# A change to a kernel

A Trainium2 kernel in raw Bass. Each change is traced through the code before it is run; then its result is given, and at the end why.

## The inputs

From the reference program:

~~~python
kernel_name = 'mk_cond_resid_d2_seqx_r2_5c0246'
~~~

The reference program's inputs, by name, type and shape:

~~~text
x: float32 [64, 128, 512]
cond_1024: float32 [64, 512]
L0_cond_W_f: float32 [512, 512]
L0_cond_b_f: float32 [512]
L0_cond_W_i: float32 [512, 512]
L0_cond_b_i: float32 [512]
L0_cond_W_h: float32 [512, 512]
L0_cond_b_h: float32 [512]
L1_cond_W_z: float32 [512, 512]
L1_cond_U_z: float32 [512, 512]
L1_cond_C_z: float32 [512, 512]
L1_cond_b_z: float32 [512]
L1_cond_W_r: float32 [512, 512]
L1_cond_U_r: float32 [512, 512]
L1_cond_C_r: float32 [512, 512]
L1_cond_b_r: float32 [512]
L1_cond_W: float32 [512, 512]
L1_cond_U: float32 [512, 512]
L1_cond_C: float32 [512, 512]
L1_cond_b: float32 [512]
~~~

## The kernel

This version passes the check below. Parts that the changes do not touch are left out, as marked.

~~~python
from contextlib import ExitStack
import concourse.bass as bass
from concourse import mybir
F32 = mybir.dt.float32
F32R = mybir.dt.float32r
F16 = mybir.dt.float16
BF16 = mybir.dt.bfloat16
I32 = mybir.dt.int32
ALU = mybir.AluOpType
ACT = mybir.ActivationFunctionType
AX = mybir.AxisListType
P = 128
KT = 4
B = 64
T = 128
NCH = 16
BC = B // NCH
TC = T // NCH
# ... lines 19 to 24 left out
WIDE = 3
EARLY = NCH - 2
LOOK = 4
LAST_LOOK = 9
PARTS = TC // 2
WARM = 14
# ... lines 31 to 37 stand in the diff
def build(nc, x, cond, w1, b1, w2, u2, c2, b2, out):
    ctx = ExitStack()
    with ctx:
        def sb(name, n, dt=F32):
            return ctx.enter_context(nc.sbuf_tensor(name, [P, n], dt))
        def sem(name):
            return ctx.enter_context(nc.semaphore(name))
        x1d = nc.dram_tensor("x1_scratch", [P, KT, NCH, BC * T], F32, kind="Internal").ap()
# ... lines 46 to 56 left out
        AR = sb("AR", 16768)
# ... lines 58 to 78 left out
        sw_from = [AR[:, 6144:8192], over("SWfrom", xs_at + 24576, 2048), AR[:, 6144:8192]]
# ... lines 80 to 82 left out
        TA, TB = (Lb[:, i * 512:(i + 1) * 512].rearrange("p (k n) -> p k n", k=2) for i in range(2))
        DV = AR[:, 16384:16768].rearrange("p (g e b) -> p g e b", g=3, e=2)
# ... lines 85 to 95 left out
        hn, Hst = two_each[0:2], two_each[2:4]
        xbuf = [raw01[:, 2048:4096], ST[:, 0:2048], raw01[:, 0:2048]]
        HL, RL = (sb(n, 2 * KT * B, F16)[:, :].rearrange("p (e s b) -> p e s b", e=KT, s=2) for n in ("HL", "RL"))
        hhi, hlo, rhi, rlo = HL[:, :, 0], HL[:, :, 1], RL[:, :, 0], RL[:, :, 1]
# ... lines 100 to 121 left out
        def by_k(a):
            return a.rearrange("p (k n) -> p k n", k=KT)
# ... lines 124 to 155 left out
        d_x1r = [sem(f"d_x1r_{i}") for i in range(4)]
        d_out = [sem(f"d_out_{i}") for i in range(4)]
        d_last = {tt: sem(f"d_last_{tt}") for tt in LAST}
# ... lines 159 to 177 left out
        s_x1hi, s_x1lo = sem("x1hi"), sem("x1lo")
        s_prj, s_xp = sem("prj"), sem("xp")
        d_sw, s_sws, s_swhi, s_swlo = [sem(f"d_sw_{i}") for i in range(3)], sem("sw_sums"), sem("sw_hi"), sem("sw_lo")
        s_xs, s_ux1, s_dv = sem("x1_sums"), sem("ux1"), sem("dv")
        s_xa, s_prev, s_predv = sem("xp_by_act"), sem("v_in_bank"), sem("dv_in_bank")
        s_R, s_Z, s_C = sem("R"), sem("Z"), sem("C")
        s_rh, s_pr, s_zh, s_pz, s_ch, s_pc = (sem(n) for n in ("r_high", "prer_", "z_high", "prez_", "c_high", "preh_"))
        s_r, s_rhi, s_rf, s_rlo = (sem(n) for n in ("r", "rhi", "rf_", "rlo"))
        s_zc, s_z, s_zch, s_hh, s_t1 = (sem(n) for n in ("zc_", "z", "zch", "hh", "t1_"))
        s_hhi, s_H, s_hlo, s_hn, s_y = (sem(n) for n in ("hhi", "H", "hlo", "hn_", "y"))
# ... lines 188 to 214 left out
        R, C, Z, PB = (0, 1), (2, 3), 4, (5, 6, 7)
        def by_seven(j):
            return QUICK <= j < NCH - 1
        turns = []
# ... lines 219 to 223 left out
        def products_of(i):
            return 3 * KT * (KT if turns[i][0] == NCH - 1 else 1)
        def of_seven(i, *ms):
            return 0 <= i < len(turns) and by_seven(turns[i][0]) and turns[i][2] in ms
        def turns_of(j):
            return [i for i in range(len(turns)) if turns[i][0] == j]
        def by_act(i):
            return of_seven(i, 0, 4)
        xp_count, xa_count = [], []
        for i in range(len(turns)):
            xp_count.append((xp_count[-1] if i else 0) + (0 if by_act(i) else 2 if turns[i][0] == NCH - 1 else 1))
            xa_count.append((xa_count[-1] if i else 0) + by_act(i))
        def preloads(i, m):
            return sum(of_seven(n, m) for n in range(i + 1))
        def bank_ready(i):
            if of_seven(i, 1):
                return s_prev, preloads(i, 1)
            if of_seven(i, 3):
                return s_predv, preloads(i, 3)
            return (s_xa, xa_count[i - 3]) if by_act(i - 3) else (s_xp, xp_count[i - 3])
        def fills_of_step(t):
            j, tt = divmod(t, TC)
            if j < NCH - 2:
                todo = [(i, n) for i in turns_of(j + 1) for n in range(products_of(i))]
                return todo[len(todo) * tt // TC:len(todo) * (tt + 1) // TC]
            todo = [(i, n) for i in turns_of(NCH - 1) for n in range(products_of(i))]
            i, n = t - TC * (NCH - 2), 2 * TC - 2
            return todo[len(todo) * i // n:len(todo) * (i + 1) // n] if i < n else []
        def look(t):
            j = t // TC
            return LAST_LOOK if j >= NCH - 2 else 2 * LOOK if by_seven(j + 1) else LOOK
        def complete(items):
            return [i for i, n in items if n == products_of(i) - 1]
        def done_first(t):
            return complete(fills_of_step(t)[:look(t)]) if t >= 0 else []
        def done_second(t):
            return complete(fills_of_step(t)[look(t):]) if t >= 0 else []
        def xp_ready(t, g):
            j, tt = divmod(t, TC)
            if j < NCH - 1:
                return xp_count[turn(j, g, TURNS - 1 if by_seven(j) else KT - 1)]
# ... lines 265 to 276 stand in the diff
        def raw_rows(j, e, a, b):
            return raw[j % 4].rearrange("p (e n t) -> p e n t", e=KT, t=TC)[:, e, a * BC:b * BC]
        def by_step(a, n):
            return a.rearrange("p (n t) -> p t n", n=n)
        def chunks(j):
            return slice(0, CE * TC if j < 2 else 512)
# ... lines 283 to 287 left out
        def blocks_of(j, m):
            y, z = XB[j % 2].rearrange("p h k (u n) -> p h k u n", u=2), XT[j % 2]
            return {0: (TB, z[:, :, 0]), 1: (x1_block(j, 0, 0), y[:, :, 0:2, 0]), 2: (TB, y[:, :, 0:2, 1]), 3: (TA, z[:, :, 1]),
                    4: (x1_block(j, 1, 0), y[:, :, 2:4, 0]), 5: (x1_block(j, 1, 1), y[:, :, 2:4, 1]), 6: (TA, z[:, :, 2])}[m]
        def x1_block(j, kk, half):
            return raw[j % 4].rearrange("p (k n t) -> p k t n", k=KT, t=TC)[:, 2 * kk:2 * kk + 2, 4 * half:4 * half + 4]
        def by_4(a):
            return a.rearrange("p (t n) -> p t n", t=TC // 2)
        def by_k4(a):
            return a.rearrange("p k (t n) -> p k t n", t=TC // 2)
# ... lines 298 to 306 left out
        def two(a, h):
            return a[:, 2 * h:2 * h + 2]
        block = ctx.enter_context(nc.Block())
        @block.sync
        def _(sp):
            def load_w1(i):
                g, half = W1_ORDER[i]
                sp.dma_start(half256(stage_k(g), half), half256(by_k(staged[g]), half)).then_inc(d_w1[i], 16)
# ... lines 315 to 333 left out
            for q in range(NQ):
# ... lines 335 to 342 left out
                if q == 2 * WIDE:
                    sp.wait_ge(s_mm[2], 4 * WIDE)
                    for g in C_ORDER:
                        sp.dma_start(CW[:, g], by_k(staged[C_STAGE[g]])).then_inc(d_stage[C_STAGE[g]], 16)
# ... lines 347 to 365 left out
            def load_x1(j, i):
                e, a = i // 2, i % 2 * (NCH // 2)
                sp.dma_start(raw_rows(j, e, a, a + NCH // 2), x1_rows(j, e, a, a + NCH // 2)).then_inc(d_x1r[j % 4], 16)
            def load_sw(i):
                sp.dma_start(sw_from[i], staged[(WR, WZ, WH)[i]]).then_inc(d_sw[i], 16)
            for i in range(PIECES):
                load_x1(2, i)
            sp.wait_ge(s_mm[2], 4 * NCH)
            load_sw(0)
            load_sw(1)
            for j in range(NCH):
                for tt in range(TC):
                    if j + 3 < NCH:
                        if tt:
                            sp.wait_ge(s_y, TC * j + tt)
                        load_x1(j + 3, tt)
                    if j == 1 and tt == TC - 2:
                        sp.wait_ge(s_swlo, KT)
                        load_sw(2)
                if j < NCH - 1:
                    sp.wait_ge(s_y, TC * (j + 1))
                    sp.dma_start(out[j], raw[j % 4]).then_inc(d_out[j % 4], 16)
                    if j + 4 < NCH:
                        sp.wait_ge(d_out[j % 4], 16 * (j // 4 + 1))
                else:
                    for i, tt in enumerate(LAST):
                        a = LAST[i - 1] + 1 if i else 0
                        sp.wait_ge(s_y, TC * j + tt + 1)
                        sp.dma_start(out[j].rearrange("p (t n) -> p t n", t=TC)[:, a:tt + 1],
                                     YL[:, a:tt + 1].rearrange("p t e b -> p t (e b)")).then_inc(d_last[tt], 16)
            for j in range(NCH - 5, NCH - 1):
                sp.wait_ge(d_out[j % 4], 16 * (j // 4 + 1))
            for tt in LAST:
                sp.wait_ge(d_last[tt], 16)
        @block.scalar
        def _(act):
            def w1_hi(i):
                g, half = W1_ORDER[i]
                act.wait_ge(d_w1[i], 16)
                act.activation(half256(W[:, g, 0], half), half256(stage_k(g), half), ACT.Copy).then_inc(s_w1hi, 1)
            w1_hi(0)
            for i, k in enumerate((0, 2)):
                act.wait_ge(d_x0[i], 16)
                act.activation(XS[:, 0, 0, k:k + 2], by_k(xbuf[0])[:, k:k + 2], ACT.Copy).then_inc(s_x0hi, 1)
            for i in range(1, 6):
                w1_hi(i)
            def x_hi(c):
# ... lines 413 to 415 left out
                if c < WIDE:
                    act.activation(XS[:, c % 2, 0], by_k(xbuf[c % 3]), ACT.Copy).then_inc(s_xhi, 1)
                    return
                act.wait_ge(s_up, scaled(XS0 + c))
                act.activation(XH[c % 2][:, 0], by_k(xbuf[c % 3]), ACT.Copy, scale=up[:, scale(XS0 + c)]).then_inc(s_xhi, 1)
            def w1_magnitudes(g):
                act.activation(WH1[:, g, 0], stage_k(g), ACT.Abs, accum_out=mx[:, scale(W1S + g)]).then_inc(s_maxw, 1)
            def w1x_hi(i):
                g = W1_SPLIT[i]
                act.wait_ge(s_up, scaled(W1S + g))
                act.activation(WH1[:, g, 0], stage_k(g), ACT.Copy, scale=up[:, scale(W1S + g)]).then_inc(s_w1xhi, 1)
# ... lines 427 to 431 left out
            def split_hi(r, half):
                k = slice(2 * half, 2 * half + 2)
                act.wait_ge(s_up, scaled(r))
                act.activation(split_place(r)[:, 0, k], stage_k(SPLIT[r])[:, k], ACT.Copy, scale=up[:, scale(r)]).then_inc(s_shi, 1)
            def early_hi():
# ... lines 437 to 439 left out
                for e in range(KT):
                    v, high = x1_split(0, 0, e)
                    act.activation(high, v, ACT.Copy, scale=up[:, scale(X1)]).then_inc(s_ehi, 1)
            def x1_hi(j, i):
                if i == 0:
                    act.wait_ge(*((d_x1r[j % 4], 16 * PIECES * ((j + 2) // 4)) if j > 1 else (d_early[1], 16 * KT)))
                    if j == 1:
                        act.wait_ge(s_mm[2], 4 * (NCH - 1))
                    elif j == 2:
                        act.wait_ge(s_pb, 3)
                    else:
                        act.wait_ge(s_prj, turns_of(j - 2)[-1] + 1)
                if by_seven(j):
                    m = BLOCKS[i]
                    if m in SUM_ORDER:
                        act.wait_ge(s_xs, summed(j, m))
                    v, halves = blocks_of(j, m)
                    if m in SUM_ORDER:
                        act.activation(halves[:, 0], v, ACT.Copy, scale=up[:, scale(X1)]).then_inc(s_x1hi, 1)
                        return
                    for k in range(2):
                        op = act.activation(by_4(halves[:, 0, k]), v[:, k], ACT.Copy, scale=up[:, scale(X1)])
                    op.then_inc(s_x1hi, 1)
                    return
                v, high = x1_split(j, 0, i)
                act.activation(high, v, ACT.Copy, scale=up[:, scale(X1)]).then_inc(s_x1hi, 1)
            def sw_hi(i, k):
                act.wait_ge(s_sws, 4 * (i + 1))
                act.activation(SW[i][:, 0, k], by_k(sw_from[i])[:, k], ACT.Copy, scale=up[:, scale(i)]).then_inc(s_swhi, 1)
            def put(i, v, done):
                g = turns[i][1]
                gi = W2_ORDER.index(g)
                act.activation(ps[PB[i % 3]][:, :].rearrange("p (e t n) -> p e t n", e=2, t=TC // 2),
                               v.unsqueeze(2).to_broadcast([P, 2, TC // 2, B]), ACT.Copy, scale=ux1[:, gi:gi + 1]).then_inc(done, 1)
            def put_v(i):
                act.wait_ge(s_ux1, 1)
                act.wait_ge(s_xp, xp_count[i - 3])
                put(i, V[:, turns[i][1], 0:2], s_prev)
            def take(i):
                j, g, m = turns[i]
                gi = W2_ORDER.index(g)
                act.wait_ge(s_prj, i + 1)
                if m == 4:
                    act.activation(xp_block(j, g, 0, 0), by_e(ps[PB[i % 3]][:, :]), ACT.Copy, scale=dx1[:, gi:gi + 1]).then_inc(s_xa, 1)
                    return
                if of_seven(i - 1, 6):
                    act.wait_ge(s_xp, xp_count[i - 1])
# ... lines 487 to 494 stand in the diff
                    e = n % KT
                    if n == 0:
                        act.wait_ge(d_b1, 16)
                    c = q // 2
                    back = [dx[:, c, g:g + 1] if c >= WIDE else 1.0 for g in range(2)]
# ... lines 500 to 516 left out
            def exps(q):
# ... lines 518 to 521 left out
                act.activation(Eb.rearrange("p (s t) -> p s t", t=T), Ls[:, :, 1:T + 1], ACT.Exp).then_inc(s_expl, 1)
# ... lines 523 to 571 left out
            for c in (EARLY, EARLY + 1):
                act.wait_ge(*x1_whole(c))
                v = x1c[c % 2].rearrange("p (r j t) -> p j r t", j=NCH, t=TC)[:, 0:2]
                act.activation(LT[:, c % 2], v, ACT.Copy).then_inc(s_late, 1)
            for j, c in LATE:
# ... lines 577 to 579 left out
                act.activation(late_dst(0, j, c), late_src(j, c), ACT.Copy, scale=up[:, scale(X1)]).then_inc(s_lasthi, 1)
            for e in range(KT):
                x1_hi(1, e)
            for t in range(T):
                j, tt = divmod(t, TC)
                u = t - 1
                if t == 0:
                    act.wait_ge(s_xpa, 12)
                    act.wait_ge(s_xpb, KT * (B_ORDER.index(0) + 1))
                    act.activation(zg, XP[0][:, 0, :, 0:B], ACT.Sigmoid).then_inc(s_z, 1)
                    act.wait_ge(s_xpb, KT * (B_ORDER.index(2) + 1))
                    for h in range(2):
                        act.activation(two(hg, h), two(XP[0][:, 2, :, 0:B], h), ACT.Tanh).then_inc(s_hh, 1)
                    act.wait_ge(s_t1, 2)
                else:
# ... lines 595 to 606 stand in the diff
                    for i in done_first(t):
                        if of_seven(i + 3, 1):
                            put_v(i + 3)
# ... lines 610 to 626 stand in the diff
                        sw_hi(i, t - SUMS[i] - 2)
        @block.vector
        def _(dve):
            dve.memset(HL, 0.0).then_inc(s_hzero, 1)
            def w1_lo(i):
                g, half = W1_ORDER[i]
                dve.wait_ge(s_w1hi, i + 1)
                dve.tensor_tensor(half256(W[:, g, 1], half), half256(stage_k(g), half), half256(WF[:, g, 0], half),
                                  ALU.subtract).then_inc(s_w1lo, 1)
            w1_lo(0)
            for i, k in enumerate((0, 2)):
                dve.wait_ge(s_x0hi, i + 1)
                dve.tensor_tensor(XS[:, 0, 1, k:k + 2], by_k(xbuf[0])[:, k:k + 2], XF[:, 0, 0, k:k + 2],
                                  ALU.subtract).then_inc(s_x0lo, 1)
# ... lines 641 to 648 left out
            def rest_largest():
# ... lines 650 to 655 left out
                dve.tensor_tensor(mx[:, scale(REST)], bound[:, 0:1], bound[:, 1:2], ALU.add).then_inc(s_rest, 1)
            w1h_largest()
            x_largest(0)
            def gates(q):
# ... lines 660 to 664 left out
                dve.scalar_tensor_tensor(out=G, in0=F, scalar=EPS, in1=I, op0=ALU.add, op1=ALU.add).then_inc(s_gs, 1)
                dve.wait_ge(s_gs, q + 1)
                dve.scalar_tensor_tensor(out=F, in0=G, scalar=EPS, in1=F, op0=ALU.mult, op1=ALU.add).then_inc(s_fe, 1)
            def candidate(n):
# ... lines 669 to 675 left out
                dve.scalar_tensor_tensor(out=i, in0=ps[bank(2, n)][:, :], scalar=(B1[:, 2] if c < WIDE else bx[:, c])[:, e:e + 1],
                                         in1=i, op0=ALU.add, op1=ALU.mult).then_inc(s_ni, 1)
            def scan_logs(q):
# ... lines 679 to 688 left out
                dve.tensor_tensor(g8, Ls[:, :, 0:T], g8, ALU.add).then_inc(s_arg, 1)
            def hidden(q):
# ... lines 691 to 694 left out
                if c < WIDE:
                    dve.tensor_tensor(I, I, G, ALU.mult).then_inc(s_s, 1)
                else:
                    dve.scalar_tensor_tensor(out=I, in0=I, scalar=dx[:, c, 2:3], in1=G, op0=ALU.mult, op1=ALU.mult).then_inc(s_s, 1)
# ... lines 699 to 706 left out
                for n in (2 * q, 2 * q + 1):
                    if c in DIRECT:
                        dve.tensor_tensor_scan(G[:, slot(n)], MK, I[:, slot(n)], 0.0, ALU.mult, ALU.add).then_inc(s_scanh, 1)
                        continue
                    y = HB[c % 2][:, h * 1024:(h + 1) * 1024]
                    dve.tensor_tensor_scan(y[:, slot(n)], MK, I[:, slot(n)], 0.0, ALU.mult, ALU.add).then_inc(s_scanh, 1)
            def finish(q):
# ... lines 714 to 716 left out
                if c == NCH - 1:
                    dve.wait_ge(*x_landed(c))
                    dve.tensor_tensor(g, g, xbuf[c % 3][:, h * 1024:(h + 1) * 1024], ALU.add).then_inc(s_px, 1)
# ... lines 720 to 722 left out
                dve.tensor_tensor(o, o, g, ALU.add).then_inc(s_x1, 1)
            def x_lo(c):
                dve.wait_ge(s_xhi, c)
                if c < WIDE:
                    dve.tensor_tensor(XS[:, c % 2, 1], by_k(xbuf[c % 3]), XF[:, c % 2, 0], ALU.subtract).then_inc(s_xlo, 1)
                else:
                    dve.scalar_tensor_tensor(out=XH[c % 2][:, 1], in0=by_k(xbuf[c % 3]), scalar=up[:, scale(XS0 + c)],
                                             in1=XH[c % 2][:, 0], op0=ALU.mult, op1=ALU.subtract).then_inc(s_xlo, 1)
            def exponent(i):
# ... lines 732 to 747 left out
                dve.tensor_scalar(dn[:, c], ee[:, c], least, f, ALU.max, ALU.mult).then_inc(s_dn, 1)
                dve.wait_ge(s_inv, n)
                dve.tensor_scalar(up[:, c], er[:, c], 2.0 / least, 2.0 ** 13 / room, ALU.min, ALU.mult).then_inc(s_up, 1)
                if i >= XS0:
                    dve.wait_ge(s_dn, n)
                    dve.tensor_scalar(dx[:, i - XS0], dn[:, W1S:W1S + 3], dn[:, c], None, ALU.mult).then_inc(s_dx, 1)
                    dve.wait_ge(s_up, n)
                    dve.tensor_scalar(bx[:, i - XS0], B1[:, 2], up[:, scale(W1S + 2)], up[:, c], ALU.mult, ALU.mult).then_inc(s_bx, 1)
                if i == X1:
                    dve.wait_ge(s_dn, n)
                    dve.tensor_scalar(dx1[:, :], dn[:, 0:3], dn[:, c], None, ALU.mult).then_inc(s_dx1, 1)
                    dve.wait_ge(s_up, n)
                    dve.tensor_scalar(ux1[:, :], up[:, 0:3], up[:, c], None, ALU.mult).then_inc(s_ux1, 1)
            def x1_bound():
                dve.wait_ge(s_allx, NCH)
                dve.tensor_reduce(bound[:, 2:3], ag[:, XS0:XS0 + NCH], AX.X, ALU.max).then_inc(s_bound, 1)
                dve.tensor_scalar(bound[:, 3:4], ag[:, scale(W1S + 2)], 2.0 * KT * P, 2.0, ALU.mult, ALU.add).then_inc(s_bound, 1)
                dve.wait_ge(s_restall, 1)
                dve.tensor_scalar(bound[:, 0:1], ag[:, scale(REST)], 2.0, None, ALU.mult).then_inc(s_bound, 1)
                dve.wait_ge(s_bound, 3)
                dve.tensor_tensor(bound[:, 1:2], bound[:, 2:3], bound[:, 3:4], ALU.mult).then_inc(s_bound, 1)
                dve.wait_ge(s_bound, 4)
                dve.tensor_tensor(ag[:, scale(X1)], bound[:, 1:2], bound[:, 0:1], ALU.add).then_inc(s_bound, 1)
            def w1x_lo(i):
                g = W1_SPLIT[i]
                dve.wait_ge(s_w1xhi, i + 1)
                dve.scalar_tensor_tensor(out=WH1[:, g, 1], in0=stage_k(g), scalar=up[:, scale(W1S + g)], in1=WH1[:, g, 0],
                                         op0=ALU.mult, op1=ALU.subtract).then_inc(s_w1xlo, 1)
            def split_lo(r, half):
                k = slice(2 * half, 2 * half + 2)
                dve.wait_ge(s_shi, 2 * r + half + 1)
                dve.scalar_tensor_tensor(out=split_place(r)[:, 1, k], in0=stage_k(SPLIT[r])[:, k], scalar=up[:, scale(r)],
                                         in1=split_place(r)[:, 0, k], op0=ALU.mult, op1=ALU.subtract).then_inc(s_slo, 1)
            def early_lo():
                for e in range(KT):
                    dve.wait_ge(s_ehi, e + 1)
                    (v, high), (_, low) = x1_split(0, 0, e), x1_split(0, 1, e)
                    dve.scalar_tensor_tensor(out=low, in0=v, scalar=up[:, scale(X1)], in1=high,
                                             op0=ALU.mult, op1=ALU.subtract).then_inc(s_elo, 1)
            def x1_lo(j, i):
                dve.wait_ge(s_x1hi, halves_of(j - 1) + i + 1)
                if by_seven(j):
                    v, halves = blocks_of(j, BLOCKS[i])
                    high, low = halves[:, 0], halves[:, 1]
                    if BLOCKS[i] not in SUM_ORDER:
                        for k in range(2):
                            op = dve.scalar_tensor_tensor(out=by_4(low[:, k]), in0=v[:, k], scalar=up[:, scale(X1)],
                                                          in1=by_4(high[:, k]), op0=ALU.mult, op1=ALU.subtract)
                        op.then_inc(s_x1lo, 1)
                        return
                else:
# ... lines 799 to 804 stand in the diff
                                         in1=SW[i][:, 0, k], op0=ALU.mult, op1=ALU.subtract).then_inc(s_swlo, 1)
            def add_b2(g):
                if g == C_ORDER[0]:
                    dve.wait_ge(d_b2, 16)
                dve.wait_ge(s_cmm, C_ORDER.index(g) + 1)
                for e in range(KT):
                    op = dve.tensor_scalar(V[:, g, e], ps[bank("v", g)][:, e * B:(e + 1) * B], B2[:, g, e:e + 1], None, ALU.add)
# ... lines 812 to 844 left out
            def evacuate_a(n):
# ... lines 846 to 850 left out
                dve.scalar_tensor_tensor(out=XP[0][:, g, e].rearrange("p (t n) -> p t n", t=TC)[:, :, 0:CE],
                                         in0=by_step(ps[bank("a", n)][:, 0:CE * TC], CE), scalar=dx1[:, n // KT:n // KT + 1],
                                         in1=V[:, g, e, 0:CE].unsqueeze(1).to_broadcast([P, TC, CE]),
                                         op0=ALU.mult, op1=ALU.add).then_inc(s_xpa, 1)
            def evacuate_b(n):
# ... lines 856 to 858 left out
                dve.scalar_tensor_tensor(out=XP[0][:, g, e].rearrange("p (t n) -> p t n", t=TC)[:, :, CE:],
# ... lines 860 to 862 left out
                                         op0=ALU.mult, op1=ALU.add).then_inc(s_xpb, 1)
# ... lines 864 to 869 left out
            def late_lo(i):
                j, c = LATE[i]
                dve.wait_ge(s_lasthi, i + 1)
                dve.scalar_tensor_tensor(out=late_dst(1, j, c), in0=late_src(j, c), scalar=up[:, scale(X1)],
                                         in1=late_dst(0, j, c), op0=ALU.mult, op1=ALU.subtract).then_inc(s_lastlo, 1)
# ... lines 875 to 889 left out
            def evacuate(i, step=None):
                j, g, m = turns[i]
                if i == 0:
                    dve.wait_ge(d_x1d[0], 16 * (NCH // 2))
                    dve.wait_ge(d_x1d[1], 16 * (NCH // 2))
                    dve.wait_ge(s_lasthi, 4)
                dve.wait_ge(s_prj, i + 1)
                gi = W2_ORDER.index(g)
                p = ps[PB[i % 3]][:, :]
                if j == NCH - 1:
                    out = XP[j % 2][:, g, :, (2 * m + step) * B:(2 * m + step + 1) * B]
                    src, v = p.rearrange("p (e t n) -> p t e n", e=KT, t=2)[:, step], V[:, g]
                elif not by_seven(j):
                    out = XP[j % 2][:, g, m].rearrange("p (t n) -> p t n", t=TC)
                    src, v = by_step(p, B), V[:, g, m].unsqueeze(1).to_broadcast([P, TC, B])
                elif m == 1:
                    dve.wait_ge(s_xa, xa_count[i])
                    out, src, v = Y1, p, Y1
                elif m == 2:
                    dve.wait_ge(s_xp, xp_count[i] - 1)
                    out, src, v = Y2, p, Y1
                else:
                    dve.wait_ge(s_xp, xp_count[turn(j, g, 2)])
                    out = xp_block(j, g, int(m != 5), int(m != 6))
                    src, v = by_e(p), by_e(Y2 if m == 3 else Y1)
                dve.scalar_tensor_tensor(out=out, in0=src, scalar=dx1[:, gi:gi + 1], in1=v,
                                         op0=ALU.mult, op1=ALU.add).then_inc(s_xp, 1)
            def in_parts(i):
                return turns[i][0] == NCH - 1
            def evacuate_first(t):
                for i in [n for n in done_second(t - 1) if in_parts(n)] + done_first(t):
                    if not by_act(i):
                        evacuate(i, 0)
            def evacuate_second(t):
                for i in done_second(t - 1) + done_first(t):
# ... lines 925 to 931 stand in the diff
                joint = is_joint(t, g)
                w = 2 * B if joint else B
                src = ps[b][:, 0:len(es) * w].rearrange("p (e b) -> p e b", e=len(es))
                xx = XP[j % 2][:, g, es[0]:es[-1] + 1, tt * B:(tt + 1) * B]
                o = dst[:, es[0]:es[-1] + 1]
                if j == 0:
                    dve.wait_ge(s_xpa, KT * (W2_ORDER.index(g) + 1))
                    dve.wait_ge(s_xpb, KT * (B_ORDER.index(g) + 1))
                else:
                    dve.wait_ge(s_xp, xp_ready(t, g))
                    if by_seven(j):
                        dve.wait_ge(s_xa, xa_count[turn(j, g, 4)])
                op = dve.scalar_tensor_tensor(out=o, in0=src[:, :, 0:B], scalar=dn[:, scale(3 + g)], in1=xx,
                                              op0=ALU.mult, op1=ALU.add)
                if joint:
                    op.then_inc(s_high, 1)
                    dve.wait_ge(s_high, count)
                    op = dve.scalar_tensor_tensor(out=o, in0=src[:, :, B:], scalar=dn[:, scale(3 + g)], in1=o,
                                                  op0=ALU.mult, op1=ALU.add)
                op.then_inc(s_done, 1)
            for t in range(T):
                j, tt = divmod(t, TC)
                Hp, Hn = Hst[(t + 1) % 2], Hst[t % 2]
                u = t - 1
                if t == 0:
                    for h in range(2):
                        dve.wait_ge(s_hh, h + 1)
                        dve.wait_ge(s_z, 1)
                        dve.scalar_tensor_tensor(out=two(Hn, h), in0=two(hg, h), scalar=HS, in1=two(zg, h),
                                                 op0=ALU.mult, op1=ALU.mult).then_inc(s_t1, 1)
                    for h in range(2):
                        dve.wait_ge(s_t1, h + 1)
                        dve.tensor_copy(two(hhi, h), two(Hn, h)).then_inc(s_hhi, 1)
                    dve.wait_ge(s_hhi, 2)
                    dve.tensor_tensor(hlo, Hn, hhi, ALU.subtract).then_inc(s_hlo, 1)
                    evacuate_first(t)
                    evacuate_second(t)
                    continue
                for h in range(2):
                    dve.wait_ge(s_R, 2 * u + h + 1)
# ... lines 972 to 988 stand in the diff
                    dve.wait_ge(s_C, 2 * u + h + 1)
                    add_x(t, hg, C[h], 2, (2 * h, 2 * h + 1), s_ch, s_pc, 2 * u + h + 1)
                for h in range(2):
                    dve.wait_ge(s_hh, 2 * t + h + 1)
                    if h == 0:
# ... lines 994 to 1000 stand in the diff
                            dve.wait_ge(s_zch, u + 1)
                        dve.tensor_tensor(two(hhi, h), two(t1, h), two(zc, h), ALU.add).then_inc(s_hhi, 1)
# ... lines 1003 to 1014 stand in the diff
                    x1_lo(j + 2, tt - 3)
                if t == 2:
                    dve.tensor_tensor(DV, V[:, :, 2:4], V[:, :, 0:2], ALU.subtract).then_inc(s_dv, 1)
            dve.wait_ge(s_hn, T)
            dve.wait_ge(s_y, T - 1)
            dve.tensor_tensor(YL[:, TC - 1],
                              raw[(NCH - 1) % 4].rearrange("p (e n t) -> p t e n", e=KT, t=TC)[:, TC - 1],
                              hn[(T - 1) % 2], ALU.add).then_inc(s_y, 1)
        @block.tensor
        def _(pe):
# ... lines 1025 to 1039 left out
            for q in range(NQ):
# ... lines 1041 to 1043 left out
                for i, (g, a) in enumerate(pair_order(q)):
# ... lines 1045 to 1047 left out
                    for n in range(12):
                        (wp, xp), k = PRODUCTS[n // KT], n % KT
                        if c == WIDE and a == 0 and h == 0:
                            if n == 0:
                                pe.wait_ge(s_w1xhi, W1_SPLIT.index(g) + 1)
                            if n == KT:
                                pe.wait_ge(s_w1xlo, W1_SPLIT.index(g) + 1)
# ... lines 1055 to 1101 left out
            def ready(j, g, m, i, n):
# ... lines 1103 to 1114 left out
                if n == 2 * KT:
                    pe.wait_ge(s_x1lo, count)
# ... lines 1117 to 1177 left out
            for t in range(T):
# ... lines 1179 to 1192 left out
                if u:
                    pe.wait_ge(s_pz, u)
# ... lines 1195 to 1205 left out
                for item in fill[look(t):]:
                    project(*item)
        @block.gpsimd
        def _(pool):
            pool.memset(MK, 1.0).then_inc(s_ones, 1)
            pool.wait_ge(s_ones, 1)
            pool.memset(MK.rearrange("p (s t) -> p s t", t=T)[:, :, 0:1], 0.0).then_inc(s_mask, 1)
# ... lines 1213 to 1223 left out
            for q in range(2, NQ, 2):
# ... lines 1225 to 1229 left out
                    largest(XS0 + c + 2, (s_maxx, c + 3), s_allx)
                pool.wait_ge(s_h0, q)
                if c - 1 in DIRECT:
                    pool.wait_ge(s_x1, directs(q - 1))
                pool.dma_start(x1c[(c - 1) % 2], x[c - 1], accum_op=ALU.add).then_inc(d_add[(c - 1) % 2], 16)
                if c - 1 not in DIRECT:
# ... lines 1236 to 1267 stand in the diff
                pool.wait_ge(s_late, c - EARLY + 1)
                pool.tensor_copy(raw[j].rearrange("p (e n) -> p e n", e=KT)[:, :, c * 32:(c + 1) * 32], late_src(j, c)).then_inc(s_lateraw, 1)
            for t in range(T):
# ... lines 1271 to 1277 stand in the diff
                        pool.wait_ge(s_elo, KT)
                        pool.wait_ge(s_lateraw, len(LATE))
                    if j >= 1 and tt == 0:
                        pool.wait_ge(s_x1lo, halves_of(j))
# ... lines 1282 to 1292 stand in the diff
    from concourse.bass_utils import run_bass_kernel_spmd as run
    a = {k: np.asarray(v) for k, v in inputs.items()}
    f32 = np.float32
    tile = lambda w: np.ascontiguousarray(w.reshape(KT, P, 512).transpose(1, 0, 2).reshape(P, KT * 512))
    bias = lambda *b: np.ascontiguousarray(np.stack([v.reshape(KT, P) for v in b]).transpose(2, 0, 1))
    arrays = {
        "x": np.ascontiguousarray(a["x"].reshape(NCH, BC, T, KT, P).transpose(0, 4, 3, 1, 2).reshape(NCH, P, 2048)),
# ... lines 1300 to 1303 left out
    for n, k in (("w1f", "L0_cond_W_f"), ("w1i", "L0_cond_W_i"), ("w1h", "L0_cond_W_h")):
        arrays[n] = tile(np.ascontiguousarray(a[k].T))
# ... lines 1306 to 1316 left out
    first = y[:-1].reshape(NCH - 1, P, KT, B, TC).transpose(3, 0, 4, 2, 1).reshape(B, T - TC, KT * P)
    last = y[-1].reshape(P, TC, KT, B).transpose(3, 1, 2, 0).reshape(B, TC, KT * P)
    return np.concatenate([first, last], axis=1)
~~~

## The check

Each version is built for the chip and then run in the instruction-level simulator with its race detector on. The run must end, and the outputs must be finite and agree with the reference within bounds. A version can fail by a data race, a semaphore race, a deadlock, NaN or inf, wrong values, a read of memory that it has not written, or a refusal by the build. The simulator fills memory that was never written with NaN and refuses most reads of bytes that still belong to an earlier tile.

## Change 1, to the kernel above

~~~diff
--- before.py
+++ after.py
@@ -31,7 +31,7 @@
 JOINT = 2 * TC
 QUICK = 4
 TURNS = 7
-SUMS = (7, 11, 15)
+SUMS = (5, 9, 13)
 PIECES = 8
 LAST = (3, 6, 7)
 PRODUCTS = ((0, 0), (1, 0), (0, 1))
@@ -265,12 +265,24 @@
             return xp_count[turn(j, g, tt // 2)] - (1 - tt % 2)
         def halves_of(j):
             return sum(TURNS if by_seven(c) else KT for c in range(1, j + 1))
-        BLOCKS = (1, 3, 0, 4, 5, 2, 6)
+        BLOCKS = (1, 3, 4, 0, 5, 6, 2)
         SUM_ORDER = (3, 0, 6, 2)
         def summed(j, m):
             return 4 * (j - QUICK) + SUM_ORDER.index(m) + 1
         def is_joint(t, g):
-            return g == 0 and t < JOINT or g == 2 and t < TC
+            return g != 1 and t < JOINT
+        def halved_by_act(t):
+            return TC * (QUICK - 2) <= t < TC * (NCH - 2)
+        def made(t):
+            return sum(2 if halved_by_act(n) else 1 for n in range(1, t + 1))
+        def opens_first(t, i):
+            return (i, 0) in fills_of_step(t)[:look(t)]
+        def done_soon(t):
+            todo = fills_of_step(t)[look(t):]
+            i = ([n for n in complete(todo) if not by_act(n)] or [None])[0]
+            if not halved_by_act(t) or i is None or turns[i][0] == NCH - 1 or of_seven(i, 1) and i - 1 in complete(todo):
+                return None
+            return i if len(todo) - todo.index((i, products_of(i) - 1)) > 8 else None
         CE = EARLY * BC
         def x1_rows(j, e, a, b):
             return x1d[:, e, a:b].rearrange("p c (b j t) -> p (c b) j t", j=NCH, t=TC)[:, :, j]
@@ -487,8 +499,9 @@
                 act.wait_ge(s_dv, 1)
                 act.wait_ge(s_dx1, 1)
                 act.activation(Y1, ps[PB[i % 3]][:, :], ACT.Copy, scale=dx1[:, gi:gi + 1]).then_inc(s_xa, 1)
-                act.wait_ge(s_xa, xa_count[i])
-                put(i + 3, DV[:, g], s_predv)
+            def put_dv(i):
+                act.wait_ge(s_xa, xa_count[i - 3])
+                put(i, DV[:, turns[i][1]], s_predv)
             def sigmoids(q):
                 F, I = Fb[q % 2], Ib[q % 2]
                 for n in (2 * q, 2 * q + 1):
@@ -595,12 +608,26 @@
                     for h in range(2):
                         act.wait_ge(s_pr, 2 * u + h + 1)
                         act.activation(two(rg, h), two(rg, h), ACT.Sigmoid).then_inc(s_r, 1)
-                    for i in done_second(t - 1):
-                        if of_seven(i + 3, 1):
+                    before = done_second(t - 1)
+                    for i in before:
+                        if of_seven(i + 3, 1) and opens_first(t, i + 3):
                             put_v(i + 3)
+                    if halved_by_act(t):
+                        for h in range(2):
+                            act.wait_ge(s_rf, made(u) + h + 1)
+                            act.activation(two(rhi, h), two(rf, h), ACT.Copy).then_inc(s_rhi, 1)
+                    for i in before:
+                        if of_seven(i + 3, 1) and not opens_first(t, i + 3):
+                            put_v(i + 3)
+                        if of_seven(i, 0) and not opens_first(t, i + 3):
+                            put_dv(i + 3)
                     for i in done_first(t):
                         if by_act(i):
                             take(i)
+                            if of_seven(i, 0):
+                                put_dv(i + 3)
+                    if by_seven(j + 2) and tt != 6:
+                        x1_hi(j + 2, min(tt, TURNS - 1))
                     act.wait_ge(s_pz, u + 1)
                     act.activation(zc, zg, ACT.Sigmoid, scale=-1.0).then_inc(s_zc, 1)
                     act.activation(zg, zg, ACT.Sigmoid).then_inc(s_z, 1)
@@ -610,17 +637,20 @@
                     for h in range(2):
                         act.wait_ge(s_pc, 2 * u + h + 1)
                         act.activation(two(hg, h), two(hg, h), ACT.Tanh).then_inc(s_hh, 1)
-                    act.wait_ge(s_H, u + 1)
+                    if halved_by_act(t):
+                        for h in range(2):
+                            act.wait_ge(s_H, made(u) + h + 1)
+                            act.activation(two(hhi, h), two(Hst[t % 2], h), ACT.Copy).then_inc(s_hhi, 1)
+                    act.wait_ge(s_H, made(t))
                 if t >= 2:
                     act.wait_ge(s_y, t - 1)
                 act.activation(hn[t % 2], Hst[t % 2], ACT.Copy, scale=1.0 / HS).then_inc(s_hn, 1)
                 for i in done_second(t):
                     if by_act(i):
                         take(i)
-                if by_seven(j + 2):
-                    if tt < TURNS:
-                        x1_hi(j + 2, tt)
-                elif 2 <= tt < 6 and j + 2 < NCH:
+                        if of_seven(i, 0) and opens_first(t + 1, i + 3):
+                            put_dv(i + 3)
+                if not by_seven(j + 2) and 2 <= tt < 6 and j + 2 < NCH:
                     x1_hi(j + 2, tt - 2)
                 for i in range(3):
                     if 2 <= t - SUMS[i] < 2 + KT:
@@ -799,6 +829,30 @@
                     (v, high), (_, low) = x1_split(j, 0, i), x1_split(j, 1, i)
                 dve.scalar_tensor_tensor(out=low, in0=v, scalar=up[:, scale(X1)], in1=high,
                                          op0=ALU.mult, op1=ALU.subtract).then_inc(s_x1lo, 1)
+            def x1_sum(j, m):
+                n = summed(j, m)
+                dve.wait_ge(s_x1lo, halves_of(j - 1) + {3: 0, 0: 0, 6: BLOCKS.index(3) + 1, 2: BLOCKS.index(0) + 1}[m])
+                if m == 3:
+                    dve.wait_ge(d_x1r[j % 4], 16 * PIECES * ((j + 2) // 4))
+                else:
+                    dve.wait_ge(s_xs, n - 1)
+                o, a, b, op = {3: (TA, x1_block(j, 1, 1), x1_block(j, 0, 1), ALU.subtract),
+                               0: (TB, by_k4(TA), x1_block(j, 0, 0), ALU.add),
+                               6: (TA, x1_block(j, 1, 0), by_k4(TB), ALU.subtract),
+                               2: (TB, x1_block(j, 0, 1), x1_block(j, 0, 0), ALU.subtract)}[m]
+                dve.tensor_tensor(by_k4(o), a, b, op).then_inc(s_xs, 1)
+            def sw_sums(i, part):
+                a11, a21, a12, a22 = (by_k(sw_from[i])[:, 2 * k:2 * k + 2, 256 * e:256 * e + 256] for k in range(2) for e in range(2))
+                if part == 0:
+                    dve.wait_ge(d_sw[i], 16)
+                    dve.tensor_tensor(a22, a21, a22, ALU.add).then_inc(s_sws, 1)
+                    dve.wait_ge(s_sws, 4 * i + 1)
+                    dve.tensor_tensor(a21, a11, a21, ALU.subtract).then_inc(s_sws, 1)
+                else:
+                    dve.wait_ge(s_sws, 4 * i + 2)
+                    dve.tensor_tensor(a11, a22, a11, ALU.subtract).then_inc(s_sws, 1)
+                    dve.wait_ge(s_sws, 4 * i + 3)
+                    dve.tensor_tensor(a12, a12, a11, ALU.subtract).then_inc(s_sws, 1)
             def sw_lo(i, k):
                 dve.wait_ge(s_swhi, KT * i + k + 1)
                 dve.scalar_tensor_tensor(out=SW[i][:, 1, k], in0=by_k(sw_from[i])[:, k], scalar=up[:, scale(i)],
@@ -925,7 +979,7 @@
                     if in_parts(i):
                         evacuate(i, 1)
                 for i in done_second(t):
-                    if not in_parts(i) and not by_act(i):
+                    if not in_parts(i) and not by_act(i) and i != done_soon(t):
                         evacuate(i)
             def add_x(t, dst, b, g, es, s_high, s_done, count):
                 j, tt = divmod(t, TC)
@@ -972,17 +1026,32 @@
                     add_x(t, rg, R[h], 1, (2 * h, 2 * h + 1), s_rh, s_pr, 2 * u + h + 1)
                 for h in range(2):
                     dve.wait_ge(s_r, 2 * u + h + 1)
-                    dve.tensor_tensor(two(rhi, h), two(rg, h), two(Hp, h), ALU.mult).then_inc(s_rhi, 1)
-                dve.tensor_tensor(rf, rg, Hp, ALU.mult).then_inc(s_rf, 1)
+                    if halved_by_act(t):
+                        dve.tensor_tensor(two(rf, h), two(rg, h), two(Hp, h), ALU.mult).then_inc(s_rf, 1)
+                    else:
+                        dve.tensor_tensor(two(rhi, h), two(rg, h), two(Hp, h), ALU.mult).then_inc(s_rhi, 1)
+                if halved_by_act(t):
+                    dve.wait_ge(s_Z, u + 1)
+                    add_x(t, zg, Z, 0, (0, 1, 2, 3), s_zh, s_pz, u + 1)
+                else:
+                    dve.tensor_tensor(rf, rg, Hp, ALU.mult).then_inc(s_rf, 1)
                 dve.wait_ge(s_rhi, 2 * u + 2)
-                dve.wait_ge(s_rf, u + 1)
+                dve.wait_ge(s_rf, made(t))
                 dve.tensor_tensor(rlo, rf, rhi, ALU.subtract).then_inc(s_rlo, 1)
-                dve.wait_ge(s_Z, u + 1)
-                add_x(t, zg, Z, 0, (0, 1, 2, 3), s_zh, s_pz, u + 1)
+                if not halved_by_act(t):
+                    dve.wait_ge(s_Z, u + 1)
+                    add_x(t, zg, Z, 0, (0, 1, 2, 3), s_zh, s_pz, u + 1)
                 evacuate_first(t)
-                if by_seven(j + 2) and tt:
-                    x1_lo(j + 2, tt - 1)
+                if by_seven(j + 2):
+                    if tt == 6:
+                        x1_sum(j + 2, 2)
+                    if tt:
+                        x1_lo(j + 2, tt - 1)
+                    if tt in (0, 2, 4):
+                        x1_sum(j + 2, SUM_ORDER[tt // 2])
                 for i in range(3):
+                    if 0 <= t - SUMS[i] < 2:
+                        sw_sums(i, t - SUMS[i])
                     if 3 <= t - SUMS[i] < 3 + KT:
                         sw_lo(i, t - SUMS[i] - 3)
                 for h in range(2):
@@ -994,7 +1063,16 @@
                         dve.wait_ge(s_z, t + 1)
                     dve.scalar_tensor_tensor(out=two(t1, h), in0=two(hg, h), scalar=HS, in1=two(zg, h),
                                              op0=ALU.mult, op1=ALU.mult).then_inc(s_t1, 1)
-                if t < T - 1:
+                if halved_by_act(t):
+                    dve.wait_ge(s_hn, t - 1)
+                    for h in range(2):
+                        dve.wait_ge(s_t1, 2 * t + h + 1)
+                        if h == 0:
+                            dve.wait_ge(s_zch, u + 1)
+                        dve.tensor_tensor(two(Hn, h), two(t1, h), two(zc, h), ALU.add).then_inc(s_H, 1)
+                    if done_soon(t) is not None:
+                        evacuate(done_soon(t))
+                elif t < T - 1:
                     for h in range(2):
                         dve.wait_ge(s_t1, 2 * t + h + 1)
                         if h == 0:
@@ -1003,12 +1081,13 @@
                 else:
                     dve.wait_ge(s_t1, 2 * t + 2)
                     dve.wait_ge(s_zch, u + 1)
-                if t >= 2:
-                    dve.wait_ge(s_hn, t - 1)
-                dve.tensor_tensor(Hn, t1, zc, ALU.add).then_inc(s_H, 1)
+                if not halved_by_act(t):
+                    if t >= 2:
+                        dve.wait_ge(s_hn, t - 1)
+                    dve.tensor_tensor(Hn, t1, zc, ALU.add).then_inc(s_H, 1)
                 if t < T - 1:
                     dve.wait_ge(s_hhi, 2 * t + 2)
-                    dve.wait_ge(s_H, u + 1)
+                    dve.wait_ge(s_H, made(t))
                     dve.tensor_tensor(hlo, Hn, hhi, ALU.subtract).then_inc(s_hlo, 1)
                 evacuate_second(t)
                 if not by_seven(j + 2) and 3 <= tt < 7 and j + 2 < NCH:
@@ -1236,32 +1315,6 @@
                     pool.wait_ge(d_add[(c - 1) % 2], 16 * ((c - 1) // 2 + 1))
                     pool.wait_ge(s_scanh, 2 * q)
                     pool.dma_start(x1c[(c - 1) % 2], HB[(c - 1) % 2], accum_op=ALU.add).then_inc(d_sum[(c - 1) % 2], 16)
-            def x1_sum(j, m):
-                n = summed(j, m)
-                pool.wait_ge(s_x1lo, halves_of(j - 1) + {3: 0, 0: 0, 6: BLOCKS.index(3) + 1, 2: BLOCKS.index(0) + 1}[m])
-                if m == 3:
-                    pool.wait_ge(d_x1r[j % 4], 16 * PIECES * ((j + 2) // 4))
-                else:
-                    pool.wait_ge(s_xs, n - 1)
-                o, a, b, op = {3: (TA, x1_block(j, 1, 1), x1_block(j, 0, 1), ALU.subtract),
-                               0: (TB, by_k4(TA), x1_block(j, 0, 0), ALU.add),
-                               6: (TA, x1_block(j, 1, 0), by_k4(TB), ALU.subtract),
-                               2: (TB, x1_block(j, 0, 1), x1_block(j, 0, 0), ALU.subtract)}[m]
-                for k in range(2):
-                    last = pool.tensor_tensor(by_4(o[:, k]), a[:, k], b[:, k], op)
-                last.then_inc(s_xs, 1)
-            def sw_sums(i, part):
-                a11, a21, a12, a22 = (by_k(sw_from[i])[:, 2 * k:2 * k + 2, 256 * e:256 * e + 256] for k in range(2) for e in range(2))
-                if part == 0:
-                    pool.wait_ge(d_sw[i], 16)
-                    pool.tensor_tensor(a22, a21, a22, ALU.add).then_inc(s_sws, 1)
-                    pool.wait_ge(s_sws, 4 * i + 1)
-                    pool.tensor_tensor(a21, a11, a21, ALU.subtract).then_inc(s_sws, 1)
-                else:
-                    pool.wait_ge(s_sws, 4 * i + 2)
-                    pool.tensor_tensor(a11, a22, a11, ALU.subtract).then_inc(s_sws, 1)
-                    pool.wait_ge(s_sws, 4 * i + 3)
-                    pool.tensor_tensor(a12, a12, a11, ALU.subtract).then_inc(s_sws, 1)
             pool.wait_ge(s_slo, 10)
             pool.wait_ge(s_xlo, NCH - 2)
             for j, c in LATE:
@@ -1271,7 +1324,7 @@
                 j, tt = divmod(t, TC)
                 if t:
                     pool.wait_ge(s_zc, t)
-                    pool.wait_ge(*((s_H, t - 1) if t > 1 else (s_t1, 2)))
+                    pool.wait_ge(*((s_H, made(t - 1)) if t > 1 else (s_t1, 2)))
                     pool.tensor_tensor(zc, zc, Hst[(t + 1) % 2], ALU.mult).then_inc(s_zch, 1)
                 if t < T - 1:
                     if j == 0 and tt == 0:
@@ -1282,11 +1335,6 @@
                     pool.wait_ge(s_hn, t + 1)
                     v = raw[j % 4].rearrange("p (e n t) -> p t e n", e=KT, t=TC)[:, tt]
                     pool.tensor_tensor(v if j < NCH - 1 else YL[:, tt], v, hn[t % 2], ALU.add).then_inc(s_y, 1)
-                if by_seven(j + 2) and tt in (0, 1, 3, 4):
-                    x1_sum(j + 2, SUM_ORDER[(0, 1, 3, 4).index(tt)])
-                for i in range(3):
-                    if 0 <= t - SUMS[i] < 2:
-                        sw_sums(i, t - SUMS[i])
 def kernel(**inputs):
     import numpy as np
     import concourse.bacc as bacc
~~~

### Trace

1. The diff, in order.
 - Constants: `SUMS` goes from (7, 11, 15) to (5, 9, 13). It times `sw_sums`, `sw_hi` and `sw_lo`, so it touches AR[6144:8192], SWfrom, SW, `d_sw`, `s_sws`, `s_swhi` and `s_swlo`.
 - Helpers: new `BLOCKS` order; `is_joint` gains g=2 for t in 8..15; new `halved_by_act`, `made`, `opens_first` and `done_soon`.
 - ACT `take`: the DV put is split out as `put_dv`, on banks 5 to 7 with `s_predv`.
 - ACT loop: rhi and hhi halves made by ACT for t in 16..111 (`s_rf`, `s_rhi`, `s_H`, `s_hhi`); puts reordered; `x1_hi` moved earlier and skipped at tt=6.
 - DVE: receives `x1_sum` (TA, TB, raw, `s_xs`) and `sw_sums` (`d_sw`, `s_sws`).
 - `evacuate_second`: skips `done_soon(t)`.
 - DVE loop: rf in halves, Z add moved up, the sums called, Hn in halves, the early evacuation, waits on `made`.
 - Pool: loses both sum functions and their calls; its `s_H` wait becomes `made(t - 1)`.

2. Counts of `made`. TC is 8, so `halved_by_act` holds for 16 <= t < 112. made(1)=1, made(15)=15, made(16)=17, made(111)=207, made(112)=208, made(127)=223. DVE increments `s_H` once per step from t=1, and twice in 16..111, so after step t the value is made(t). At t=16 ACT waits for 15+0+1=16 and then 17, one per half. At t=112 DVE adds one and ACT waits for 208. `s_rf` follows the same counts. Both close on `sum(2 if halved_by_act(n) else 1 ...)`.

3. Do `s_rhi` and `s_hhi` suffer from changing their incrementing engine? At t=15 DVE waits for `s_rhi` 2*14+2=30 before rlo; ACT's first increment at t=16 comes after `act.wait_ge(s_rf, made(u) + h + 1)`, fed by a later DVE instruction. At t=111 DVE waits for 2*110+2=222 before its own increments resume at 112. For `s_hhi` the wait `dve.wait_ge(s_hhi, 2 * t + 2)` does the same at both edges. Closed.

4. The x1 sums in chunk j, for j+2 in 4..14. DVE forms sum 3 at tt=0, 0 at tt=2, 6 at tt=4 and 2 at tt=6. ACT takes BLOCKS (1,3,4,0,5,6,2) at tt=0..5 and 7. Block 3 at tt=1 follows the sum at tt=0, block 0 at tt=3 the sum at tt=2, block 6 at tt=5 the sum at tt=4, and block 2 at tt=7 the sum at tt=6.
 TA is rewritten by sum 6 at tt=4. Its reader, block 3, has index 1, and its `x1_lo` ran at tt=2; the wait offset BLOCKS.index(3)+1=2 agrees. TB is rewritten at tt=6 after block 0 (index 3), whose `x1_lo` ran at tt=4; the offset is 4. `x1_lo` itself waits for `s_x1hi`, so ACT's reads are covered. At the next chunk, sum 3 waits for all of `halves_of(j - 1)`. Closed.

5. Operand legality of the moved sums. `dve.tensor_tensor(by_k4(o), a, b, op)` has operands [P,2,4,64], three free dimensions, with raw's steps 512, 1 and 8. The Trainium skill's page on DVE scalar operands names the layout `s3s3d3_tt` as three 3-D patterns, which three free dimensions fit. All operands are in SBUF. The `sw_sums` operands have two free dimensions. No fault follows here.

6. `is_joint` for g=2, t in 8..15. In `add_x` the width becomes 128 columns per e, and two e give 256 columns of one bank, within 512. `s_ch` is awaited at 2u+h+1. Since g=2 is joint for t=1..15 without a gap, the increments are 1, 2, ..., 30 and match. PE's lines for this are left out, so whether its matmuls follow `is_joint` cannot be read here.

7. `sw_sums` on DVE, run by hand. The call is `if 0 <= t - SUMS[i] < 2: sw_sums(i, t - SUMS[i])`.
 - i=0: t=5 and 6. `load_sw(0)` is issued by SP before its step loop, after `s_mm[2]`; no step of the recurrence is needed for it. ACT `sw_hi` at t=7..10, DVE `sw_lo` at 8..11.
 - i=1: t=9 and 10, loaded together with i=0. `sw_hi` 11..14, `sw_lo` 12..15.
 - i=2: t=13 and 14. At t=13 part 0 starts with `dve.wait_ge(d_sw[i], 16)`, that is `d_sw[2]`.

8. Who raises `d_sw[2]`, and when? Only `load_sw(2)` does, in SP's loop, which the diff leaves alone: `if j == 1 and tt == TC - 2:` then `sp.wait_ge(s_swlo, KT)` and `load_sw(2)`. In that same iteration, j=1, tt=6, SP has first executed `sp.wait_ge(s_y, TC * j + tt)`, since j+3=4 < 16 and tt is non-zero. That value is 14. The `s_swlo` part is harmless: its four increments are issued by DVE at t=8..11.

9. When does `s_y` reach 14? Pool adds one per step: `pool.wait_ge(s_hn, t + 1)`, then the tensor_tensor with `.then_inc(s_y, 1)`. The total of one per step is confirmed by `dve.wait_ge(s_y, T - 1)` at the end. The fourteenth increment is therefore the one of t=13, and it needs `s_hn` at 14.
 `s_hn` is raised once per step by ACT, from t=0, which `dve.wait_ge(s_hn, T)` confirms. The fourteenth is ACT's at t=13, behind `act.wait_ge(s_H, made(t))` with made(13)=13. The thirteenth `s_H` increment is DVE's `Hn` of step 13.

10. Is DVE's `Hn` of step 13 before or after the wait on `d_sw[2]`? In the DVE loop the order is rlo, the Z add, `evacuate_first(t)`, the `for i in range(3)` loop with `sw_sums`, then the candidate adds, t1, and only then `dve.tensor_tensor(Hn, t1, zc, ALU.add).then_inc(s_H, 1)`. The wait stands in front on the same queue, so the later instruction cannot issue.
 The cycle is: DVE t=13 waits for `d_sw[2]`; SP's load waits for `s_y` 14; Pool's y(13) waits for `s_hn` 14; ACT's hn(13) waits for `s_H` 13; that comes from DVE behind its own wait. No queue can break it.

11. Could the old placement hide the same cycle? Before, part 0 of i=2 ran on Pool at t=15, after Pool's y increments of t=0..15, so `s_y` 14 had already been reached. Moving the call to t=13, ahead of that step's state, creates the cycle. The printed lines decide this fully.

12. Remaining place, briefly. `put_dv` and `done_soon` matter only for seven-product turns, whose filling starts in chunk 3 (t>=24). Execution stops at t=13, so they cannot be met first. The race candidates of steps 3 and 4 likewise sit at t>=16, and they closed.

13. Weighing. The cycle on `d_sw[2]`, `s_y`, `s_hn` and `s_H` at step 13 holds on every schedule and involves no omitted line. The PE side of the wider joint product is unseen and would at most affect t=8..15. The forecast is a hang: DVE at step 13 waits for a weight load that SP may issue only after step 13's output has been made.

Verdict before the run: it deadlocks (chance of passing: 3 in 100).

### Result

The version deadlocked.

~~~text
DeadlockException: Deadlock detected!
simulate(): machine quiescent with 45 timeline(s) still parked — deadlock:
  core 0 I-17473: parked on SemWait { wait: SyncWait { sync_type: semaphore, id: 237, ant_name: Some("hhi"), wait_mode: sem_ge_imm, wait_value: Some(27), wait_reg: None }, receive_overhead_ns: 29 }
  core 0 I-17491: pa
~~~

## Trying a fix

Steps 8 to 10 found this cycle. The cut message's `hhi` wait for 27 = 2*13+1 needs step 13's first half, which DVE makes behind its wait on `d_sw[2]`. `load_sw(2)` must move two steps earlier with `SUMS`, to tt = 4 and `s_y` 12, still behind `s_swlo`.

~~~diff
--- before.py
+++ after.py
@@ -392,5 +392,5 @@
                             sp.wait_ge(s_y, TC * j + tt)
                         load_x1(j + 3, tt)
-                    if j == 1 and tt == TC - 2:
+                    if j == 1 and tt == TC - 4:
                         sp.wait_ge(s_swlo, KT)
                         load_sw(2)
~~~

SP now needs `s_y` 12, which step 11 supplies, and `s_swlo` 4, whose last increment DVE also issues in step 11. Neither depends on step 13, and that wait still protects AR[6144:8192]. The lead of the load over its sums is as before the change. The remaining risk is a fault first reached later: the joint products for g=2, the halves from t=16, the reordered puts, or an omitted alias of `SW`. The printed counts there close. Chance of passing: 80 in 100.

The patched version passed the check.

The run bears out the cycle on `d_sw[2]`: moving its one load was enough. It passed in the simulator only; the patched version was not run on a chip. The patch cures the fault and gives up no part of the change. The cause's "must move two steps earlier" is too strong: by the printed waits `s_y` 13 also suffices, since step 12 supplies it. So would `SUMS[2]` at 14, with the load left alone. "The lead of the load over its sums is as before the change" holds only for the step numbers: the old sums stood on Pool behind the `s_y` increment of t=15, while the new ones stand on DVE ahead of step 13's `Hn`. The wait on `d_sw[2]` covers the load either way.

## Why change 1 failed

The deciding rule comes from the code: an instruction behind an unmet wait in its engine's stream cannot supply that wait's cause. Before the change, Pool had issued its own `s_y` increments for all steps up to t=15 before it waited for this load. A chip would hang too, since these are the program's own semaphore waits.

The trace in hindsight. Steps 8 to 10 decided it, and step 11 rightly named the old protection. Step 12 is false in one point: `done_soon` is not limited to seven-product turns. It tests `halved_by_act(t)`, which holds from t=16, and at t=16..23 the turns being filled are chunk 3's ordinary ones; at t=17 it already returns one. The verdict is untouched, since execution stops at t=13. The patched version keeps the wider `is_joint`, the DVE `x1_sum` and the `made` counts, so its pass settles in the simulator the doubt step 6 left over the omitted PE lines. It also covers `put_dv` and `done_soon`, which step 12 did not trace.

To carry over. When a step-timed consumer of a DMA is moved earlier or onto the engine that produces the recurrence state, compute the step whose semaphore the issuing queue awaits before the load, and check that nothing which that semaphore needs stands behind the consumer's wait in its engine's stream.
